# A change to a kernel

A Trainium2 kernel in Tile for eight cores. Each change is traced through the code before it is run; then its result is given, and at the end why.

## The inputs

From the reference program:

~~~python
kernel_name = 'mk_seq_postln_d2_jaxref_r8_543aa2'
~~~

The reference program's inputs, by name, type and shape, before any split over the cores:

~~~text
L0_attn_x: bfloat16 [4, 1024, 128]
L0_attn_Wq: bfloat16 [128, 128]
L0_attn_bq: bfloat16 [128]
L0_attn_Wk: bfloat16 [128, 128]
L0_attn_bk: bfloat16 [128]
L0_attn_Wv: bfloat16 [128, 128]
L0_attn_bv: bfloat16 [128]
L0_attn_Wo: bfloat16 [128, 128]
L0_attn_bo: bfloat16 [128]
L0_ffn_gate_w: bfloat16 [8, 128]
L0_ffn_w1: bfloat16 [8, 128, 448]
L0_ffn_w2: bfloat16 [8, 448, 128]
L0_ffn_w3: bfloat16 [8, 128, 448]
L1_ffn_U1: bfloat16 [128, 32]
L1_ffn_V1: bfloat16 [32, 512]
L1_ffn_b1: bfloat16 [512]
L1_ffn_U2: bfloat16 [512, 32]
L1_ffn_V2: bfloat16 [32, 128]
L1_ffn_b2: bfloat16 [128]
~~~

## The kernel

This version passes the check below.

~~~python
import numpy as np
import concourse.bass as bass
from concourse import mybir
BF = mybir.dt.bfloat16
F32 = mybir.dt.float32
ACT = mybir.ActivationFunctionType
ALU = mybir.AluOpType
AX = mybir.AxisListType
B, S, D = 4, 1024, 128
E, F = 8, 448
CAP = 320
NC = 8
EPS = 1e-5
ISQ = float(1.0 / np.sqrt(128.0))
def input_shard_spec():
    return {}
def kernel(tc, ins, outs):
    nc = tc.nc
    out = outs[0]
    x = ins["L0_attn_x"]
    import ml_dtypes
    cbf = np.zeros((128, 384), dtype=np.float32)
    cbf[:, 0:128] = np.eye(128)
    cbf[:, 128:256] = np.triu(np.ones((128, 128)))
    cbf[:, 256:384] = 1.0
    cbf_dram = nc.inline_tensor(cbf.astype(ml_dtypes.bfloat16), name="consts_bf")
    before = np.zeros((NC, NC), dtype=np.float32)
    for r in range(NC):
        before[r, :r] = 1.0
    before_dram = nc.inline_tensor(before, name="cores_before")
    with tc.manual_schedule(), tc.sbuf_pool(name="cst", bufs=1) as cst, tc.sbuf_pool(
        name="wk", bufs=2
    ) as wk, tc.sbuf_pool(name="moe", bufs=3) as moe, tc.psum_pool(name="ps", bufs=1) as ps:
        def bank(shape, dtype, k, name):
            return ps.tile(shape, dtype, name=name, tag=name, offset=2048 * k)
        pid = nc.sync.partition_id()
        xn = cst.tile([128, B, 8, 128], BF, name="xn")
        xq = cst.tile([128, B, 128], BF, name="xq")
        consts = cst.tile([128, 384], BF, name="consts")
        ident, triu, ones = consts[:, 0:128], consts[:, 128:256], consts[:, 256:384]
        before_sb = cst.tile([128, NC], F32, name="before_sb")
        wq = cst.tile([128, 128], BF, name="wq")
        wkk = cst.tile([128, 128], BF, name="wkk")
        wv = cst.tile([128, 128], BF, name="wv")
        wo = cst.tile([128, 128], BF, name="wo")
        gw = cst.tile([8, 128], BF, name="gw")
        bq = cst.tile([128, 1], BF, name="bq")
        bk = cst.tile([128, 1], BF, name="bk")
        bv = cst.tile([128, 1], BF, name="bv")
        bo = cst.tile([1, 128], BF, name="bo")
        w1 = cst.tile([128, E, F], BF, name="w1")
        w3 = cst.tile([128, E, F], BF, name="w3")
        w2 = cst.tile([128, 28, 128], BF, name="w2")
        w2m = cst.tile([128, E, 128], BF, name="w2m")
        u1 = cst.tile([128, 32], BF, name="u1")
        v1 = cst.tile([32, 512], BF, name="v1")
        u2 = cst.tile([128, 4, 32], BF, name="u2")
        v2 = cst.tile([32, 128], BF, name="v2")
        b1 = cst.tile([128, 4], BF, name="b1")
        b2 = cst.tile([1, 128], BF, name="b2")
        def load_x(eng, b):
            eng.dma_start(out=xn[:, b], in_=x[b].rearrange("(p t) d -> p t d", t=8))
        nc.scalar.dma_start(out=consts[:], in_=cbf_dram[:, :])
        load_x(nc.scalar, 0)
        nc.scalar.dma_start(out=wkk[:], in_=ins["L0_attn_Wk"][:, :])
        nc.scalar.preload_act_table_set("natural_log_exp_and_others")
        nc.sync.dma_start(
            out=xq[:], in_=x[:, bass.ds(pid * 128, 128), :].rearrange("b p d -> p b d")
        )
        nc.sync.dma_start(out=wq[:], in_=ins["L0_attn_Wq"][:, :])
        with nc.allow_non_contiguous_dma("small bias columns"):
            nc.gpsimd.dma_start(out=bk[:], in_=ins["L0_attn_bk"][:].rearrange("(p o) -> p o", o=1))
            nc.gpsimd.dma_start(out=bq[:], in_=ins["L0_attn_bq"][:].rearrange("(p o) -> p o", o=1))
        load_x(nc.sync, 1)
        nc.sync.dma_start(out=wo[:], in_=ins["L0_attn_Wo"][:, :])
        nc.sync.dma_start(out=wv[:], in_=ins["L0_attn_Wv"][:, :])
        load_x(nc.sync, 2)
        load_x(nc.sync, 3)
        posi = cst.tile([128, 8, 128], mybir.dt.int32, name="posi")
        nc.gpsimd.iota(posi[:], pattern=[[1, 8], [8, 128]], base=-S // 2, channel_multiplier=0)
        posv = posi[:].rearrange("p t n -> p (t n)")
        with nc.allow_non_contiguous_dma("small bias columns"):
            nc.gpsimd.dma_start(out=bv[:], in_=ins["L0_attn_bv"][:].rearrange("(p o) -> p o", o=1))
        nc.gpsimd.dma_start(out=bo[:], in_=ins["L0_attn_bo"][:].rearrange("(o d) -> o d", o=1))
        nc.gpsimd.dma_start(out=gw[:], in_=ins["L0_ffn_gate_w"][:, :])
        w1d, w3d = ins["L0_ffn_w1"], ins["L0_ffn_w3"]
        w2f = ins["L0_ffn_w2"][:, :, :].rearrange("e f m -> (e f) m")
        nc.gpsimd.memset(w2m[:], 0.0)
        for h in range(4):
            es = slice(2 * h, 2 * h + 2)
            nc.sync.dma_start(out=w1[:, es], in_=w1d[es].rearrange("e m f -> m e f"))
            nc.sync.dma_start(out=w3[:, es], in_=w3d[es].rearrange("e m f -> m e f"))
            nc.sync.dma_start(
                out=w2[:, 7 * h : 7 * h + 7],
                in_=w2f[896 * h : 896 * (h + 1)].rearrange("(t p) m -> p t m", p=128),
            )
            if h == 0:
                w2d = ins["L0_ffn_w2"][:, :, :].rearrange("(h two) f m -> two f h m", two=2)
                w2mv = w2m[:].rearrange("p (h two) m -> p h two m", two=2)
                nc.sync.dma_start(out=w2mv[0:64, :, 0], in_=w2d[0, 384:448])
                nc.sync.dma_start(out=w2mv[64:128, :, 1], in_=w2d[1, 0:64])
        nc.sync.dma_start(
            out=before_sb[:], in_=before_dram[bass.ds(pid, 1), :].broadcast_to([128, NC])
        )
        nc.sync.dma_start(out=u1[:], in_=ins["L1_ffn_U1"][:, :])
        nc.sync.dma_start(out=v1[:], in_=ins["L1_ffn_V1"][:, :])
        nc.sync.dma_start(out=u2[:], in_=ins["L1_ffn_U2"][:, :].rearrange("(t p) r -> p t r", p=128))
        nc.sync.dma_start(out=v2[:], in_=ins["L1_ffn_V2"][:, :])
        with nc.allow_non_contiguous_dma("small bias columns"):
            nc.sync.dma_start(out=b1[:], in_=ins["L1_ffn_b1"][:].rearrange("(t p) -> p t", p=128))
        nc.sync.dma_start(out=b2[:], in_=ins["L1_ffn_b2"][:].rearrange("(o d) -> o d", o=1))
        warm = cst.tile([128, 512], BF, name="warm")
        nc.vector.memset(warm[:], 0.0)
        eps_t = cst.tile([128, 1], F32, name="eps_t")
        nc.vector.memset(eps_t[:], EPS)
        onesf = cst.tile([33, 512], BF, name="onesf")
        nc.vector.memset(onesf[:], 1.0)
        crow = cst.tile([33, 512], BF, name="crow")
        nc.vector.memset(crow[:], 0.0)
        pos2 = cst.tile([128, S], F32, name="pos2")
        maskb = cst.tile([128, S], F32, name="maskb")
        x1 = cst.tile([128, B, 128], F32, name="x1")
        x1T = cst.tile([128, B, 128], BF, name="x1T")
        x1Tf = cst.tile([128, B, 128], F32, name="x1Tf")
        W12 = cst.tile([128, 512], BF, name="W12")
        W34 = cst.tile([128, 4, 128], BF, name="W34")
        def rstd_of(dst, var, n):
            t = wk.tile([128, n], F32, name="lnv")
            nc.scalar.activation(t[:], var, ACT.Ln, bias=eps_t[:, 0:1])
            nc.scalar.activation(dst, t[:], ACT.Exp, scale=-0.5)
        def dummy(n, k=7):
            d = bank([128, 512], F32, k, "dmy")
            for i in range(n):
                nc.tensor.matmul(d[:], warm[:, 0:128], warm[:], start=True, stop=True)
        T = {}
        def xtrans(b):
            T["xtp", b] = xtp = bank([128, S], BF, 4, f"xtp{b}")
            for t in range(8):
                nc.tensor.transpose(xtp[:, t * 128 : (t + 1) * 128], xn[:, b, t], ident)
        def xcopy(b):
            T["xT", b] = xT = wk.tile([128, S], BF, name="xT", bufs=3)
            nc.vector.tensor_copy(xT[:], T["xtp", b][:])
        def scores(b, h):
            if h == 0:
                T["sp", b] = bank([128, S], F32, 2 * (b % 2), f"sp{b}")
            sp, bs, hs = T["sp", b], slice(b * 128, (b + 1) * 128), slice(h * 512, (h + 1) * 512)
            nc.tensor.matmul(sp[:, hs], crow[:, bs], onesf[:], start=True, stop=False)
            nc.tensor.matmul(sp[:, hs], QT[:, bs], T["xT", b][:, hs], start=False, stop=True)
        def ttr(b):
            T["sm", b] = sm = wk.tile([128, S], F32, name="sm_sb")
            mx = wk.tile([128, 1], F32, name="mx")
            nc.vector.tensor_tensor_reduce(
                sm[:], T["sp", b][:], maskb[:], ISQ, -3.0e38, ALU.mult, ALU.max, accum_out=mx[:]
            )
            T["nmx", b] = nmx = wk.tile([128, 1], F32, name="nmx")
            nc.vector.tensor_scalar(nmx[:], mx[:], -1.0, None, ALU.mult)
        def expo(b):
            T["pr", b] = pr = wk.tile([128, S], BF, name="pr")
            T["sum", b] = ssum = wk.tile([128, 1], F32, name="ssum")
            nc.scalar.activation(pr[:], T["sm", b][:], ACT.Exp, bias=T["nmx", b][:, 0:1], accum_out=ssum[:])
        def ptrans(b):
            T["ptp", b] = ptp = bank([128, S], BF, 5, f"ptp{b}")
            for t in range(8):
                ts = slice(t * 128, (t + 1) * 128)
                nc.tensor.transpose(ptp[:, ts], T["pr", b][:, ts], ident)
        def pcopy(b):
            T["pT", b] = pT = wk.tile([128, S], BF, name="pT")
            if b == 3:
                nc.scalar.copy(pT[:, 0:384], T["ptp", b][:, 0:384])
                nc.vector.tensor_copy(pT[:, 384:1024], T["ptp", b][:, 384:1024])
            else:
                nc.scalar.copy(pT[:], T["ptp", b][:])
        def o1mm(b):
            T["op", b] = op = bank([128, 128], F32, 6, f"op{b}")
            for t in range(8):
                nc.tensor.matmul(
                    op[:], xn[:, b, t], T["pT", b][:, t * 128 : (t + 1) * 128], start=(t == 0), stop=(t == 7)
                )
        def o1copy(b):
            T["o1", b] = o1 = wk.tile([128, 128], BF, name="o1")
            nc.scalar.copy(o1[:], T["op", b][:])
        def ymm(b):
            T["yp", b] = yp = bank([128, 128], F32, 6, f"yp{b}")
            nc.tensor.matmul(yp[:], T["o1", b][:], WT[:], start=True, stop=True)
        def ystat(b):
            rs = wk.tile([128, 1], F32, name="rs")
            nc.vector.reciprocal(rs[:], T["sum", b][:])
            T["y", b] = y = wk.tile([128, 128], F32, name="y")
            nc.vector.scalar_tensor_tensor(y[:], T["yp", b][:], rs[:, 0:1], xb[:, b], ALU.mult, ALU.add)
            st = wk.tile([128, 6], F32, name="st")
            nc.vector.bn_stats(st[:], y[:])
            T["mv", b] = mv = wk.tile([128, 2], F32, name="mv")
            nc.vector.bn_aggr(mv[:], st[:])
        def yrstd(b):
            T["rstd", b] = rstd = wk.tile([128, 1], F32, name="rstd")
            rstd_of(rstd[:], T["mv", b][:, 1:2], 1)
        def apply(b):
            nc.vector.tensor_scalar(
                x1[:, b], T["y", b][:], T["mv", b][:, 0:1], T["rstd", b][:, 0:1], ALU.subtract, ALU.mult
            )
        def x1trans(b):
            T["xt1", b] = xt1 = bank([128, 128], F32, 7, f"xt1{b}")
            nc.tensor.transpose(xt1[:], x1[:, b], identf[:])
        def x1copy(b):
            nc.vector.tensor_copy(x1T[:, b], T["xt1", b][:])
        def x1copyf(b):
            nc.scalar.copy(x1Tf[:, b], T["xt1", b][:])
        dummy(8)
        xtrans(0)
        xcopy(0)
        tpq = bank([128, 512], BF, 5, "tpq")
        for b in range(B):
            nc.tensor.transpose(tpq[:, b * 128 : (b + 1) * 128], xq[:, b], ident)
        xqT = cst.tile([128, 512], BF, name="xqT")
        nc.vector.tensor_copy(xqT[:], tpq[:])
        fp = bank([128, 260], F32, 6, "fp")
        nc.tensor.matmul(fp[:, 0:128], wq[:], wkk[:], start=True, stop=True)
        nc.tensor.matmul(fp[:, 128:129], wkk[:], bq[:], start=True, stop=True)
        nc.tensor.matmul(fp[:, 129:130], wq[:], bk[:], start=True, stop=True)
        nc.tensor.matmul(fp[0:1, 130:131], bk[:], bq[:], start=True, stop=True)
        Aq = cst.tile([128, 128], BF, name="Aq")
        nc.vector.tensor_copy(Aq[:], fp[:, 0:128])
        rcol = cst.tile([128, 1], BF, name="rcol")
        nc.vector.tensor_copy(rcol[:], fp[:, 129:130])
        fcol = cst.tile([128, 1], F32, name="fcol")
        nc.scalar.copy(fcol[:], fp[:, 128:129])
        fbb = cst.tile([1, 1], F32, name="fbb")
        nc.scalar.copy(fbb[:], fp[0:1, 130:131])
        cp = bank([1, 512], F32, 1, "cp")
        nc.tensor.matmul(cp[:], rcol[:], xqT[:], start=True, stop=True)
        qp = bank([128, 512], F32, 0, "qp")
        nc.tensor.matmul(qp[:], Aq[:], xqT[:], start=True, stop=True)
        QT = cst.tile([128, 512], BF, name="QT")
        nc.vector.tensor_scalar(crow[0:1, :], cp[:], fbb[:, 0:1], None, ALU.add)
        cf = cst.tile([1, 512], F32, name="cf")
        nc.scalar.activation(cf[:], cp[:], ACT.Identity, bias=fbb[:, 0:1])
        nc.scalar.activation(QT[:], qp[:], ACT.Identity, bias=fcol[:, 0:1])
        nc.gpsimd.tensor_tensor(crow[32:33, :], cf[:], crow[0:1, :], ALU.subtract)
        nc.vector.scalar_tensor_tensor(pos2[:], posv, -0.5 / (S / 4) ** 2, posv, ALU.mult, ALU.mult)
        nc.scalar.activation(maskb[:], pos2[:], ACT.Exp)
        xtrans(1)
        xcopy(1)
        scores(0, 0)
        scores(0, 1)
        xtrans(2)
        ttr(0)
        xcopy(2)
        scores(1, 0)
        scores(1, 1)
        tpo = bank([128, 136], BF, 7, "tpo")
        nc.tensor.transpose(tpo[:, 0:128], wo[:], ident)
        nc.tensor.transpose(tpo[:, 128:136], gw[:], consts[0:8, 0:8])
        woT = cst.tile([128, 128], BF, name="woT")
        nc.scalar.copy(woT[:], tpo[:, 0:128])
        gT = cst.tile([128, 8], F32, name="gT")
        nc.scalar.copy(gT[:], tpo[:, 128:136])
        expo(0)
        wp = bank([128, 2, 128], F32, 6, "wp")
        nc.tensor.matmul(wp[:, 0], wv[:], woT[:], start=True, stop=True)
        nc.tensor.matmul(wp[:, 1], bv[:, 0:1].broadcast_to([128, 128]), woT[:], start=True, stop=False)
        nc.tensor.matmul(wp[:, 1], onesf[0:1, 0:128], bo[:], start=False, stop=True)
        WT = cst.tile([128, 128], BF, name="WT")
        nc.vector.tensor_copy(WT[:], wp[:, 0])
        bias_s = cst.tile([128, 1, 128], F32, name="bias_s")
        nc.vector.tensor_copy(bias_s[:, 0], wp[:, 1])
        identf = cst.tile([128, 128], F32, name="identf")
        nc.gpsimd.tensor_copy(identf[:], ident)
        xb = cst.tile([128, B, 128], F32, name="xb")
        nc.gpsimd.tensor_tensor(xb[:], xq[:], bias_s[:].broadcast_to([128, B, 128]), ALU.add)
        ttr(1)
        ptrans(0)
        scores(2, 0)
        xtrans(3)
        pcopy(0)
        expo(1)
        o1mm(0)
        scores(2, 1)
        xcopy(3)
        o1copy(0)
        ymm(0)
        ttr(2)
        ptrans(1)
        scores(3, 0)
        pcopy(1)
        ystat(0)
        expo(2)
        yrstd(0)
        o1mm(1)
        scores(3, 1)
        apply(0)
        o1copy(1)
        ymm(1)
        x1trans(0)
        ttr(3)
        ptrans(2)
        pcopy(2)
        x1copy(0)
        ystat(1)
        expo(3)
        yrstd(1)
        o1mm(2)
        apply(1)
        o1copy(2)
        x1copyf(0)
        ymm(2)
        x1trans(1)
        ystat(2)
        ptrans(3)
        x1copy(1)
        pcopy(3)
        yrstd(2)
        apply(2)
        x1copyf(1)
        o1mm(3)
        x1trans(2)
        x1copy(2)
        o1copy(3)
        ymm(3)
        x1copyf(2)
        ystat(3)
        yrstd(3)
        apply(3)
        x1trans(3)
        x1copy(3)
        x1copyf(3)
        selv = None
        R = {}
        def route_logits():
            R["lg"] = lg = bank([128, B, E], F32, 6, "lg")
            for b in range(B):
                nc.tensor.matmul(lg[:, b], x1Tf[:, b], gT[:], start=True, stop=True)
        sel = cst.tile([128, B, E], BF, name="sel")
        selv = sel[:].rearrange("p b e -> p (b e)")
        pe = cst.tile([128, B, E], F32, name="pe")
        tot = cst.tile([128, 32], BF, name="tot")
        cnt = cst.tile([128, 32], F32, name="cnt")
        wgt = cst.tile([128, B, E], F32, name="wgt")
        every = cst.tile([128, NC, 32], BF, name="every")
        tmpc = cst.tile([128, NC, 32], F32, name="tmpc")
        wfin = cst.tile([128, B, E], F32, name="wfin")
        def route_top2():
            lgs = cst.tile([128, B, E], F32, name="lgs")
            nc.vector.tensor_copy(lgs[:], R["lg"][:])
            srt = cst.tile([128, B, E], F32, name="srt")
            for b in range(B):
                nc.vector.max(srt[:, b], lgs[:, b])
            nc.vector.tensor_tensor(sel[:], lgs[:], srt[:, :, 1:2].broadcast_to([128, B, E]), ALU.is_ge)
            nc.vector.tensor_tensor(pe[:], lgs[:], srt[:, :, 0:1].broadcast_to([128, B, E]), ALU.subtract)
        def route_exp():
            nc.scalar.activation(pe[:], pe[:], ACT.Exp)
            nc.scalar.preload_act_table_set("silu_and_others")
        def route_counts():
            R["cps"] = cps = bank([128, 2, 32], F32, 7, "cps")
            nc.tensor.matmul(cps[:, 0], ones, selv, start=True, stop=True)
            nc.tensor.matmul(cps[:, 1], triu, selv, start=True, stop=True)
        def route_tot():
            nc.vector.tensor_copy(tot[:], R["cps"][:, 0])
            nc.vector.tensor_copy(cnt[:], R["cps"][:, 1])
        def route_gather():
            with tc.collective(replica_groups=[list(range(NC))], shared_outs=[every[:]], sems=1) as cc:
                (recv,) = cc.sems
                cc.remote_dma_broadcast_einops(every[:], tot[:], remote_sem=recv, repeat="R p f -> S p R f")
                cc.wait_inc(recv, 16, acquire=[every[:]])
            nc.gpsimd.tensor_tensor(
                tmpc[:], every[:], before_sb[:].rearrange("p (r o) -> p r o", o=1).broadcast_to([128, NC, 32]),
                ALU.mult,
            )
        def route_probs():
            gs = cst.tile([128, B], F32, name="gs")
            nc.vector.tensor_reduce(gs[:], pe[:], AX.X, ALU.add)
            gr = cst.tile([128, B, 1], F32, name="gr")
            nc.vector.reciprocal(gr[:, :, 0], gs[:])
            nc.vector.tensor_tensor(wgt[:], pe[:], sel[:], ALU.mult)
            nc.vector.tensor_tensor(wgt[:], wgt[:], gr[:].broadcast_to([128, B, E]), ALU.mult)
        def route_finish():
            offs = cst.tile([128, 32], F32, name="offs")
            nc.vector.tensor_reduce(offs[:], tmpc[:].rearrange("p r f -> p f r"), AX.X, ALU.add)
            nc.vector.tensor_tensor(cnt[:], offs[:], cnt[:], ALU.add)
            nc.vector.scalar_tensor_tensor(
                wfin[:].rearrange("p b e -> p (b e)"), cnt[:], float(CAP) + 0.5,
                wgt[:].rearrange("p b e -> p (b e)"), ALU.is_lt, ALU.mult,
            )
        def fold_ffn(part):
            if part == 0:
                R["tpu"] = tp = bank([32, 640], BF, 7, "tpu")
                nc.tensor.transpose(tp[:, 0:128], u1[:], ident)
                for t in range(4):
                    nc.tensor.transpose(tp[:, 128 + t * 128 : 256 + t * 128], u2[:, t], ident)
                R["uT"] = uT = cst.tile([32, 640], BF, name="uT")
                nc.scalar.copy(uT[:], tp[:])
            elif part == 1:
                uT = R["uT"]
                wp2 = bank([128, 512], F32, 7, "wp2")
                nc.tensor.matmul(wp2[:], uT[:, 0:128], v1[:], start=True, stop=True)
                nc.scalar.copy(W12[:], wp2[:])
            else:
                uT = R["uT"]
                wp3 = bank([128, 4, 128], F32, 7, "wp3")
                for t in range(4):
                    nc.tensor.matmul(
                        wp3[:, t], uT[:, 128 + t * 128 : 256 + t * 128], v2[:], start=True, stop=True
                    )
                nc.scalar.copy(W34[:], wp3[:])
        acc = cst.tile([128, B, 128], F32, name="acc")
        x1v = x1T[:].rearrange("p b t -> p (b t)")
        g, ys = {}, {}
        steps = [(h, t) for h in range(4) for t in range(7)]
        def up(i):
            h, t = steps[i]
            w1p = w1[:, 2 * h : 2 * h + 2].rearrange("p e f -> p (e f)")
            w3p = w3[:, 2 * h : 2 * h + 2].rearrange("p e f -> p (e f)")
            cs = slice(t * 128, (t + 1) * 128)
            h1 = bank([128, 512], F32, i % 2, f"h1_{i}")
            h3 = bank([128, 512], F32, 2 + i % 3, f"h3_{i}")
            nc.tensor.matmul(h1[:], w1p[:, cs], x1v, start=True, stop=True)
            nc.tensor.matmul(h3[:], w3p[:, cs], x1v, start=True, stop=True)
            s = moe.tile([128, 512], BF, name="s")
            nc.scalar.activation(s[:], h1[:], ACT.Silu)
            T["h3", i], T["s", i] = h3, s
        def gate(i):
            g[i] = gt = moe.tile([128, 512], BF, name="gt", bufs=4)
            nc.vector.tensor_tensor(gt[:], T["h3", i][:], T["s", i][:], ALU.mult)
        def down(i):
            h, t = steps[i]
            for e in range(2):
                if (e == 0 and t > 3) or (e == 1 and t < 3):
                    continue
                first, last = t == 3 * e, t == 3 + 3 * e
                ee = 2 * h + e
                if first:
                    ys[ee] = bank([128, B, 128], F32, 5 + e, f"y{ee}")
                rhs = w2m[:, ee] if t == 3 else w2[:, 7 * h + t]
                for b in range(B):
                    nc.tensor.matmul(
                        ys[ee][:, b], g[i][:, b * 128 : (b + 1) * 128], rhs,
                        start=(first and b == 0), stop=last, skip_group_check=True,
                    )
        def combine(ee):
            y = ys[ee]
            if ee == E - 1:
                for b in range(B):
                    nc.vector.scalar_tensor_tensor(
                        acc[:, b], y[:, b], wfin[:, b, ee : ee + 1], acc[:, b], ALU.mult, ALU.add
                    )
                return
            tm = moe.tile([128, B, 128], F32, name="tm")
            if ee % 2 == 1:
                for b in range(B):
                    nc.scalar.activation(tm[:, b], y[:, b], ACT.Copy, scale=wfin[:, b, ee : ee + 1])
            else:
                nc.vector.tensor_tensor(tm[:], y[:], wfin[:, :, ee : ee + 1].broadcast_to([128, B, 128]), ALU.mult)
            nc.gpsimd.tensor_tensor(acc[:], (x1 if ee == 0 else acc)[:], tm[:], ALU.add)
        route_logits()
        route_top2()
        route_exp()
        for i in range(len(steps) + 2):
            if i < len(steps):
                up(i)
                gate(i)
            if i == 0:
                route_counts()
                route_tot()
                route_gather()
            if i == 1:
                route_probs()
            if i == 5:
                route_finish()
            if i in (9, 10, 11):
                fold_ffn(i - 9)
            if i >= 2:
                down(i - 2)
                h, t = steps[i - 2]
                if t == 3:
                    combine(2 * h)
                if t == 6 and h < 3:
                    combine(2 * h + 1)
            if i == len(steps) - 1:
                nc.scalar.preload_act_table_set("natural_log_exp_and_others")
        combine(7)
        def layernorm(src, dst, name, on_act):
            st = cst.tile([128, 4, 6], F32, name="st" + name)
            mv = cst.tile([128, 4, 2], F32, name="mv" + name)
            for b in range(4):
                nc.vector.bn_stats(st[:, b], src[:, b])
            for b in range(4):
                nc.vector.bn_aggr(mv[:, b], st[:, b])
            rstd = cst.tile([128, 4], F32, name="rs" + name)
            rstd_of(rstd[:], mv[:, :, 1], 4)
            nmr = cst.tile([128, 4], F32, name="nmr" + name)
            nc.vector.scalar_tensor_tensor(nmr[:], mv[:, :, 0], -1.0, rstd[:], ALU.mult, ALU.mult)
            for b in range(4):
                if b >= 4 - on_act:
                    nc.scalar.activation(
                        dst[:, b], src[:, b], ACT.Identity, bias=nmr[:, b : b + 1], scale=rstd[:, b : b + 1]
                    )
                else:
                    nc.vector.tensor_scalar(
                        dst[:, b], src[:, b], mv[:, b, 0:1], rstd[:, b : b + 1], ALU.subtract, ALU.mult
                    )
            return mv, rstd
        x2 = cst.tile([128, B, 128], BF, name="x2")
        mv2, rs2 = layernorm(acc, x2, "a", 2)
        sc = cst.tile([128, 16], F32, name="sc")
        scm = sc[:].rearrange("p (i j) -> p i j", j=4)
        dg = cst.tile([128, 4], F32, name="dg")
        nc.vector.scalar_tensor_tensor(dg[:], mv2[:, :, 1], float(np.sqrt(128.0)), rs2[:], ALU.mult, ALU.mult)
        nc.vector.tensor_tensor(sc[:, 0:16:5], dg[:], rs2[:], ALU.mult)
        for i, j in ((0, 1), (0, 2), (1, 2), (0, 3), (1, 3), (2, 3)):
            junk = wk.tile([128, 128], BF, name="junk")
            nc.vector.tensor_tensor_reduce(
                junk[:], x2[:, i], x2[:, j], ISQ, 0.0, ALU.mult, ALU.add, accum_out=scm[:, i, j : j + 1],
            )
            if i == j - 1:
                nc.gpsimd.tensor_copy(scm[:, j, 0:j], scm[:, 0:j, j])
        smx = cst.tile([128, 4, 1], F32, name="smx")
        nc.vector.tensor_reduce(smx[:, :, 0], scm, AX.X, ALU.max)
        se = cst.tile([128, 16], F32, name="se")
        sem = se[:].rearrange("p (i j) -> p i j", j=4)
        nc.vector.tensor_tensor(sem, scm, smx[:].broadcast_to([128, 4, 4]), ALU.subtract)
        nc.scalar.activation(se[:], se[:], ACT.Exp)
        ss = cst.tile([128, 4], F32, name="ss")
        nc.vector.tensor_reduce(ss[:], sem, AX.X, ALU.add)
        sr = cst.tile([128, 4, 1], F32, name="sr")
        nc.vector.reciprocal(sr[:, :, 0], ss[:])
        sa = cst.tile([128, 4, 4], F32, name="sa")
        nc.vector.tensor_tensor(sa[:], sem, sr[:].broadcast_to([128, 4, 4]), ALU.mult)
        ap = bank([128, B, 128], F32, 5, "ap")
        apv = ap[:].rearrange("p b d -> p (b d)")
        nc.tensor.matmul(apv, ident, x2[:].rearrange("p b d -> p (b d)"), start=True, stop=False)
        aws = []
        for j in range(4):
            aw = wk.tile([128, B, 128], BF, name="aw", bufs=4)
            if j == 3:
                for i in range(4):
                    nc.scalar.activation(aw[:, i], x2[:, j], ACT.Copy, scale=sa[:, i, j : j + 1])
            elif j == 2:
                nc.gpsimd.tensor_tensor(
                    aw[:], x2[:, j : j + 1].broadcast_to([128, B, 128]),
                    sa[:, :, j : j + 1].broadcast_to([128, B, 128]), ALU.mult,
                )
            else:
                for i in range(4):
                    nc.vector.tensor_scalar(aw[:, i], x2[:, j], sa[:, i, j : j + 1], None, ALU.mult)
            aws.append(aw)
        for n, j in enumerate((0, 2, 3, 1)):
            nc.tensor.matmul(apv, ident, aws[j][:].rearrange("p b d -> p (b d)"), start=False, stop=(n == 3))
        x3 = cst.tile([128, B, 128], BF, name="x3")
        layernorm(ap, x3, "b", 1)
        nc.scalar.preload_act_table_set("gelu_apprx_tanh_and_others")
        tp3 = bank([128, 512], BF, 6, "tp3")
        for b in range(B):
            nc.tensor.transpose(tp3[:, b * 128 : (b + 1) * 128], x3[:, b], ident)
        x3T = cst.tile([128, 512], BF, name="x3T")
        nc.vector.tensor_copy(x3T[:], tp3[:])
        yf = bank([128, 4, 128], F32, 4, "yf")
        x3v = x3T[:].rearrange("p (n j) -> p j n", j=4)
        for t in range(4):
            hp = bank([128, 512], F32, t, f"hp{t}")
            nc.tensor.matmul(hp[:], W12[:, t * 128 : (t + 1) * 128], x3T[:], start=True, stop=True)
            T["hT", t] = hT = wk.tile([128, 512], BF, name="hT", bufs=4)
            nc.scalar.activation(hT[:], hp[:], ACT.Gelu_apprx_tanh, bias=b1[:, t : t + 1])
        nc.scalar.preload_act_table_set("natural_log_exp_and_others")
        for j in range(4):
            nc.tensor.matmul(yf[:, j], x3v[:, j], ident, start=(j == 0), stop=False, skip_group_check=True)
            nc.tensor.matmul(yf[:, j], onesf[0:1, 0:128], b2[:], start=False, stop=False, skip_group_check=True)
        for t in range(4):
            hv = T["hT", t][:].rearrange("p (n j) -> p j n", j=4)
            for j in range(4):
                nc.tensor.matmul(yf[:, j], hv[:, j], W34[:, t], start=False, stop=(t == 3), skip_group_check=True)
        fin = cst.tile([128, 4, 128], BF, name="fin")
        layernorm(yf, fin, "c", 2)
        res = cst.tile([128, NC, 512], BF, name="res")
        with tc.collective(replica_groups=[list(range(NC))], shared_outs=[res[:]], sems=1) as cc:
            (recv,) = cc.sems
            cc.remote_dma_broadcast_einops(
                res[:], fin[:].rearrange("p j d -> p (j d)"), remote_sem=recv, repeat="R p f -> S p R f"
            )
            cc.wait_inc(recv, 16, acquire=[res[:]])
        for b in range(B):
            eng = nc.sync if b % 2 == 0 else nc.scalar
            eng.dma_start(
                out=out[b].rearrange("(r q j) d -> q r (j d)", r=NC, j=4),
                in_=res[32 * b : 32 * (b + 1)],
            )
~~~

## The check

Each version is built for the chip and then run in the instruction-level simulator with its race detector on. The run must end, and the outputs must be finite and agree with the reference within bounds. A version can fail by a data race, a semaphore race, a deadlock, NaN or inf, wrong values, a read of memory that it has not written, or a refusal by the build. The simulator fills memory that was never written with NaN and refuses most reads of bytes that still belong to an earlier tile. Tile gives a tile its slot at its first write; tiles of one tag take their slots in the order in which the code first writes them, while other ready work may be reordered; a deadlock over slots is found when the kernel is built.

## Change 1, to the kernel above

~~~diff
--- before.py
+++ after.py
@@ -33,7 +33,6 @@
     ) as wk, tc.sbuf_pool(name="moe", bufs=3) as moe, tc.psum_pool(name="ps", bufs=1) as ps:
         def bank(shape, dtype, k, name):
             return ps.tile(shape, dtype, name=name, tag=name, offset=2048 * k)
-        pid = nc.sync.partition_id()
         xn = cst.tile([128, B, 8, 128], BF, name="xn")
         xq = cst.tile([128, B, 128], BF, name="xq")
         consts = cst.tile([128, 384], BF, name="consts")
@@ -60,14 +59,15 @@
         b2 = cst.tile([1, 128], BF, name="b2")
         def load_x(eng, b):
             eng.dma_start(out=xn[:, b], in_=x[b].rearrange("(p t) d -> p t d", t=8))
-        nc.scalar.dma_start(out=consts[:], in_=cbf_dram[:, :])
-        load_x(nc.scalar, 0)
+        load_x(nc.sync, 0)
+        pid = nc.sync.partition_id()
+        nc.scalar.dma_start(out=consts[:, 0:128], in_=cbf_dram[:, 0:128])
+        nc.scalar.dma_start(out=wq[:], in_=ins["L0_attn_Wq"][:, :])
         nc.scalar.dma_start(out=wkk[:], in_=ins["L0_attn_Wk"][:, :])
         nc.scalar.preload_act_table_set("natural_log_exp_and_others")
         nc.sync.dma_start(
             out=xq[:], in_=x[:, bass.ds(pid * 128, 128), :].rearrange("b p d -> p b d")
         )
-        nc.sync.dma_start(out=wq[:], in_=ins["L0_attn_Wq"][:, :])
         with nc.allow_non_contiguous_dma("small bias columns"):
             nc.gpsimd.dma_start(out=bk[:], in_=ins["L0_attn_bk"][:].rearrange("(p o) -> p o", o=1))
             nc.gpsimd.dma_start(out=bq[:], in_=ins["L0_attn_bq"][:].rearrange("(p o) -> p o", o=1))
@@ -76,6 +76,7 @@
         nc.sync.dma_start(out=wv[:], in_=ins["L0_attn_Wv"][:, :])
         load_x(nc.sync, 2)
         load_x(nc.sync, 3)
+        nc.sync.dma_start(out=consts[:, 128:384], in_=cbf_dram[:, 128:384])
         posi = cst.tile([128, 8, 128], mybir.dt.int32, name="posi")
         nc.gpsimd.iota(posi[:], pattern=[[1, 8], [8, 128]], base=-S // 2, channel_multiplier=0)
         posv = posi[:].rearrange("p t n -> p (t n)")
@@ -113,12 +114,12 @@
         nc.vector.memset(warm[:], 0.0)
         eps_t = cst.tile([128, 1], F32, name="eps_t")
         nc.vector.memset(eps_t[:], EPS)
-        onesf = cst.tile([33, 512], BF, name="onesf")
+        onesf = cst.tile([1, 128], BF, name="onesf")
         nc.vector.memset(onesf[:], 1.0)
-        crow = cst.tile([33, 512], BF, name="crow")
-        nc.vector.memset(crow[:], 0.0)
         pos2 = cst.tile([128, S], F32, name="pos2")
+        nc.vector.scalar_tensor_tensor(pos2[:], posv, -0.5 / (S / 4) ** 2, posv, ALU.mult, ALU.mult)
         maskb = cst.tile([128, S], F32, name="maskb")
+        nc.scalar.activation(maskb[:], pos2[:], ACT.Exp)
         x1 = cst.tile([128, B, 128], F32, name="x1")
         x1T = cst.tile([128, B, 128], BF, name="x1T")
         x1Tf = cst.tile([128, B, 128], F32, name="x1Tf")
@@ -144,8 +145,8 @@
             if h == 0:
                 T["sp", b] = bank([128, S], F32, 2 * (b % 2), f"sp{b}")
             sp, bs, hs = T["sp", b], slice(b * 128, (b + 1) * 128), slice(h * 512, (h + 1) * 512)
-            nc.tensor.matmul(sp[:, hs], crow[:, bs], onesf[:], start=True, stop=False)
-            nc.tensor.matmul(sp[:, hs], QT[:, bs], T["xT", b][:, hs], start=False, stop=True)
+            nc.tensor.matmul(sp[:, hs], QT[:, bs], T["xT", b][:, hs], start=True, stop=False)
+            nc.tensor.matmul(sp[:, hs], qT[:, bs], bk[:, 0:1].broadcast_to([128, 512]), start=False, stop=True)
         def ttr(b):
             T["sm", b] = sm = wk.tile([128, S], F32, name="sm_sb")
             mx = wk.tile([128, 1], F32, name="mx")
@@ -178,7 +179,7 @@
                 )
         def o1copy(b):
             T["o1", b] = o1 = wk.tile([128, 128], BF, name="o1")
-            nc.scalar.copy(o1[:], T["op", b][:])
+            nc.vector.tensor_copy(o1[:], T["op", b][:])
         def ymm(b):
             T["yp", b] = yp = bank([128, 128], F32, 6, f"yp{b}")
             nc.tensor.matmul(yp[:], T["o1", b][:], WT[:], start=True, stop=True)
@@ -194,54 +195,53 @@
         def yrstd(b):
             T["rstd", b] = rstd = wk.tile([128, 1], F32, name="rstd")
             rstd_of(rstd[:], T["mv", b][:, 1:2], 1)
-        def apply(b):
-            nc.vector.tensor_scalar(
+        def apply(b, eng=nc.vector):
+            eng.tensor_scalar(
                 x1[:, b], T["y", b][:], T["mv", b][:, 0:1], T["rstd", b][:, 0:1], ALU.subtract, ALU.mult
             )
         def x1trans(b):
             T["xt1", b] = xt1 = bank([128, 128], F32, 7, f"xt1{b}")
             nc.tensor.transpose(xt1[:], x1[:, b], identf[:])
         def x1copy(b):
-            nc.vector.tensor_copy(x1T[:, b], T["xt1", b][:])
+            eng = nc.vector.tensor_copy if b == 3 else nc.scalar.copy
+            eng(x1T[:, b], T["xt1", b][:])
         def x1copyf(b):
             nc.scalar.copy(x1Tf[:, b], T["xt1", b][:])
-        dummy(8)
+        dummy(6)
         xtrans(0)
         xcopy(0)
-        tpq = bank([128, 512], BF, 5, "tpq")
+        tpq = bank([128, 640], BF, 5, "tpq")
+        nc.tensor.transpose(tpq[:, 512:640], wq[:], ident)
+        fp = bank([128, 129], F32, 6, "fp")
+        nc.tensor.matmul(fp[:, 0:128], wq[:], wkk[:], start=True, stop=True)
+        nc.tensor.matmul(fp[:, 128:129], wkk[:], bq[:], start=True, stop=True)
+        dummy(1)
         for b in range(B):
             nc.tensor.transpose(tpq[:, b * 128 : (b + 1) * 128], xq[:, b], ident)
         xqT = cst.tile([128, 512], BF, name="xqT")
-        nc.vector.tensor_copy(xqT[:], tpq[:])
-        fp = bank([128, 260], F32, 6, "fp")
-        nc.tensor.matmul(fp[:, 0:128], wq[:], wkk[:], start=True, stop=True)
-        nc.tensor.matmul(fp[:, 128:129], wkk[:], bq[:], start=True, stop=True)
-        nc.tensor.matmul(fp[:, 129:130], wq[:], bk[:], start=True, stop=True)
-        nc.tensor.matmul(fp[0:1, 130:131], bk[:], bq[:], start=True, stop=True)
+        wqT = cst.tile([128, 128], BF, name="wqT")
+        nc.scalar.copy(wqT[:], tpq[:, 512:640])
         Aq = cst.tile([128, 128], BF, name="Aq")
+        fcol = cst.tile([128, 1], F32, name="fcol")
         nc.vector.tensor_copy(Aq[:], fp[:, 0:128])
-        rcol = cst.tile([128, 1], BF, name="rcol")
-        nc.vector.tensor_copy(rcol[:], fp[:, 129:130])
-        fcol = cst.tile([128, 1], F32, name="fcol")
+        nc.vector.tensor_copy(xqT[:], tpq[:, 0:512])
         nc.scalar.copy(fcol[:], fp[:, 128:129])
-        fbb = cst.tile([1, 1], F32, name="fbb")
-        nc.scalar.copy(fbb[:], fp[0:1, 130:131])
-        cp = bank([1, 512], F32, 1, "cp")
-        nc.tensor.matmul(cp[:], rcol[:], xqT[:], start=True, stop=True)
-        qp = bank([128, 512], F32, 0, "qp")
+        qp = bank([128, 512], F32, 2, "qp")
         nc.tensor.matmul(qp[:], Aq[:], xqT[:], start=True, stop=True)
+        cp = bank([128, 512], F32, 3, "cp")
+        nc.tensor.matmul(cp[:], wqT[:], xqT[:], start=True, stop=True)
         QT = cst.tile([128, 512], BF, name="QT")
-        nc.vector.tensor_scalar(crow[0:1, :], cp[:], fbb[:, 0:1], None, ALU.add)
-        cf = cst.tile([1, 512], F32, name="cf")
-        nc.scalar.activation(cf[:], cp[:], ACT.Identity, bias=fbb[:, 0:1])
-        nc.scalar.activation(QT[:], qp[:], ACT.Identity, bias=fcol[:, 0:1])
-        nc.gpsimd.tensor_tensor(crow[32:33, :], cf[:], crow[0:1, :], ALU.subtract)
-        nc.vector.scalar_tensor_tensor(pos2[:], posv, -0.5 / (S / 4) ** 2, posv, ALU.mult, ALU.mult)
-        nc.scalar.activation(maskb[:], pos2[:], ACT.Exp)
+        qT = cst.tile([128, 512], BF, name="qT")
+        nc.scalar.activation(QT[:, 0:128], qp[:, 0:128], ACT.Identity, bias=fcol[:, 0:1])
+        bqf = cst.tile([128, 1], F32, name="bqf")
+        nc.gpsimd.tensor_copy(bqf[:], bq[:])
+        nc.vector.tensor_scalar(qT[:, 0:128], cp[:, 0:128], bqf[:, 0:1], None, ALU.add)
         xtrans(1)
-        xcopy(1)
         scores(0, 0)
         scores(0, 1)
+        nc.scalar.activation(QT[:, 128:512], qp[:, 128:512], ACT.Identity, bias=fcol[:, 0:1])
+        xcopy(1)
+        nc.vector.tensor_scalar(qT[:, 128:512], cp[:, 128:512], bqf[:, 0:1], None, ALU.add)
         xtrans(2)
         ttr(0)
         xcopy(2)
@@ -254,11 +254,11 @@
         nc.scalar.copy(woT[:], tpo[:, 0:128])
         gT = cst.tile([128, 8], F32, name="gT")
         nc.scalar.copy(gT[:], tpo[:, 128:136])
-        expo(0)
         wp = bank([128, 2, 128], F32, 6, "wp")
         nc.tensor.matmul(wp[:, 0], wv[:], woT[:], start=True, stop=True)
         nc.tensor.matmul(wp[:, 1], bv[:, 0:1].broadcast_to([128, 128]), woT[:], start=True, stop=False)
-        nc.tensor.matmul(wp[:, 1], onesf[0:1, 0:128], bo[:], start=False, stop=True)
+        nc.tensor.matmul(wp[:, 1], onesf[:], bo[:], start=False, stop=True)
+        expo(0)
         WT = cst.tile([128, 128], BF, name="WT")
         nc.vector.tensor_copy(WT[:], wp[:, 0])
         bias_s = cst.tile([128, 1, 128], F32, name="bias_s")
@@ -274,55 +274,53 @@
         pcopy(0)
         expo(1)
         o1mm(0)
+        o1copy(0)
         scores(2, 1)
         xcopy(3)
-        o1copy(0)
         ymm(0)
+        ystat(0)
         ttr(2)
         ptrans(1)
         scores(3, 0)
         pcopy(1)
-        ystat(0)
+        yrstd(0)
+        apply(0, nc.gpsimd)
         expo(2)
-        yrstd(0)
         o1mm(1)
+        o1copy(1)
         scores(3, 1)
-        apply(0)
-        o1copy(1)
+        x1trans(0)
+        x1copy(0)
+        x1copyf(0)
         ymm(1)
-        x1trans(0)
+        ystat(1)
         ttr(3)
         ptrans(2)
         pcopy(2)
-        x1copy(0)
-        ystat(1)
+        yrstd(1)
+        apply(1, nc.gpsimd)
         expo(3)
-        yrstd(1)
         o1mm(2)
-        apply(1)
         o1copy(2)
-        x1copyf(0)
         ymm(2)
         x1trans(1)
         ystat(2)
+        yrstd(2)
         ptrans(3)
+        pcopy(3)
         x1copy(1)
-        pcopy(3)
-        yrstd(2)
         apply(2)
-        x1copyf(1)
         o1mm(3)
+        o1copy(3)
         x1trans(2)
+        ymm(3)
         x1copy(2)
-        o1copy(3)
-        ymm(3)
-        x1copyf(2)
         ystat(3)
         yrstd(3)
+        nc.scalar.preload_act_table_set("silu_and_others")
+        x1copyf(1)
+        x1copyf(2)
         apply(3)
-        x1trans(3)
-        x1copy(3)
-        x1copyf(3)
         selv = None
         R = {}
         def route_logits():
@@ -347,8 +345,8 @@
             nc.vector.tensor_tensor(sel[:], lgs[:], srt[:, :, 1:2].broadcast_to([128, B, E]), ALU.is_ge)
             nc.vector.tensor_tensor(pe[:], lgs[:], srt[:, :, 0:1].broadcast_to([128, B, E]), ALU.subtract)
         def route_exp():
-            nc.scalar.activation(pe[:], pe[:], ACT.Exp)
-            nc.scalar.preload_act_table_set("silu_and_others")
+            R["th"] = th = cst.tile([128, B, E], F32, name="th")
+            nc.scalar.activation(th[:], pe[:], ACT.Tanh, scale=0.5)
         def route_counts():
             R["cps"] = cps = bank([128, 2, 32], F32, 7, "cps")
             nc.tensor.matmul(cps[:, 0], ones, selv, start=True, stop=True)
@@ -366,6 +364,10 @@
                 ALU.mult,
             )
         def route_probs():
+            th = R["th"]
+            nc.vector.tensor_scalar(pe[:], th[:], -1.0, 1.0, ALU.mult, ALU.add)
+            nc.vector.reciprocal(pe[:], pe[:])
+            nc.vector.scalar_tensor_tensor(pe[:], th[:], 1.0, pe[:], ALU.add, ALU.mult)
             gs = cst.tile([128, B], F32, name="gs")
             nc.vector.tensor_reduce(gs[:], pe[:], AX.X, ALU.add)
             gr = cst.tile([128, B, 1], F32, name="gr")
@@ -405,18 +407,19 @@
         x1v = x1T[:].rearrange("p b t -> p (b t)")
         g, ys = {}, {}
         steps = [(h, t) for h in range(4) for t in range(7)]
-        def up(i):
+        def up_mm(i, b0=0, b1=4):
             h, t = steps[i]
             w1p = w1[:, 2 * h : 2 * h + 2].rearrange("p e f -> p (e f)")
             w3p = w3[:, 2 * h : 2 * h + 2].rearrange("p e f -> p (e f)")
-            cs = slice(t * 128, (t + 1) * 128)
-            h1 = bank([128, 512], F32, i % 2, f"h1_{i}")
-            h3 = bank([128, 512], F32, 2 + i % 3, f"h3_{i}")
-            nc.tensor.matmul(h1[:], w1p[:, cs], x1v, start=True, stop=True)
-            nc.tensor.matmul(h3[:], w3p[:, cs], x1v, start=True, stop=True)
-            s = moe.tile([128, 512], BF, name="s")
-            nc.scalar.activation(s[:], h1[:], ACT.Silu)
-            T["h3", i], T["s", i] = h3, s
+            cs, bs = slice(t * 128, (t + 1) * 128), slice(b0 * 128, b1 * 128)
+            if b0 == 0:
+                T["h1", i] = bank([128, 512], F32, i % 2, f"h1_{i}")
+                T["h3", i] = bank([128, 512], F32, 2 + i % 3, f"h3_{i}")
+            for h_, w in ((T["h1", i], w1p), (T["h3", i], w3p)):
+                nc.tensor.matmul(h_[:, bs], w[:, cs], x1v[:, bs], start=True, stop=True, skip_group_check=True)
+        def silu(i):
+            T["s", i] = s = moe.tile([128, 512], BF, name="s")
+            nc.scalar.activation(s[:], T["h1", i][:], ACT.Silu)
         def gate(i):
             g[i] = gt = moe.tile([128, 512], BF, name="gt", bufs=4)
             nc.vector.tensor_tensor(gt[:], T["h3", i][:], T["s", i][:], ALU.mult)
@@ -437,46 +440,67 @@
                     )
         def combine(ee):
             y = ys[ee]
-            if ee == E - 1:
-                for b in range(B):
-                    nc.vector.scalar_tensor_tensor(
-                        acc[:, b], y[:, b], wfin[:, b, ee : ee + 1], acc[:, b], ALU.mult, ALU.add
-                    )
-                return
             tm = moe.tile([128, B, 128], F32, name="tm")
+            def add():
+                nc.gpsimd.tensor_tensor(acc[:], (x1 if ee == 0 else acc)[:], tm[:], ALU.add)
+            def piece(bs):
+                def run():
+                    for b in bs:
+                        nc.scalar.activation(tm[:, b], y[:, b], ACT.Copy, scale=wfin[:, b, ee : ee + 1])
+                return run
             if ee % 2 == 1:
-                for b in range(B):
-                    nc.scalar.activation(tm[:, b], y[:, b], ACT.Copy, scale=wfin[:, b, ee : ee + 1])
-            else:
-                nc.vector.tensor_tensor(tm[:], y[:], wfin[:, :, ee : ee + 1].broadcast_to([128, B, 128]), ALU.mult)
-            nc.gpsimd.tensor_tensor(acc[:], (x1 if ee == 0 else acc)[:], tm[:], ALU.add)
-        route_logits()
-        route_top2()
-        route_exp()
-        for i in range(len(steps) + 2):
-            if i < len(steps):
-                up(i)
-                gate(i)
-            if i == 0:
+                return [piece((0, 1)), piece((2, 3)), add]
+            nc.vector.tensor_tensor(tm[:], y[:], wfin[:, :, ee : ee + 1].broadcast_to([128, B, 128]), ALU.mult)
+            add()
+            return []
+        up_mm(0, 0, 3)
+        up_mm(1, 0, 3)
+        x1trans(3)
+        x1copy(3)
+        x1copyf(3)
+        later = []
+        n = len(steps)
+        for i in range(n + 2):
+            if i < n:
+                up_mm(i, 3 if i < 2 else 0)
+            if i == 1:
+                route_logits()
+                route_top2()
+                route_exp()
+            if i < n:
+                silu(i)
+            if i == 1:
                 route_counts()
                 route_tot()
                 route_gather()
-            if i == 1:
+                gate(0)
+                gate(1)
                 route_probs()
-            if i == 5:
+            elif 1 < i < n:
+                gate(i)
+            if i == 6:
                 route_finish()
             if i in (9, 10, 11):
                 fold_ffn(i - 9)
+            if i == n - 1:
+                nc.scalar.preload_act_table_set("natural_log_exp_and_others")
+            if later:
+                later.pop(0)()
             if i >= 2:
                 down(i - 2)
                 h, t = steps[i - 2]
                 if t == 3:
-                    combine(2 * h)
+                    if h == 0:
+                        first = lambda: combine(0)
+                        later += [lambda: None, lambda: later.extend(combine(0))]
+                    else:
+                        later += combine(2 * h)
                 if t == 6 and h < 3:
-                    combine(2 * h + 1)
-            if i == len(steps) - 1:
-                nc.scalar.preload_act_table_set("natural_log_exp_and_others")
-        combine(7)
+                    later += combine(2 * h + 1)
+        for b in range(B):
+            nc.vector.scalar_tensor_tensor(
+                acc[:, b], ys[7][:, b], wfin[:, b, 7:8], acc[:, b], ALU.mult, ALU.add
+            )
         def layernorm(src, dst, name, on_act):
             st = cst.tile([128, 4, 6], F32, name="st" + name)
             mv = cst.tile([128, 4, 2], F32, name="mv" + name)
~~~

### Trace

1. Hunks in order.
- `pid` moves behind `load_x(nc.sync, 0)`. `consts` loads in two parts, with columns 128:384 late on sync. `wq` moves to the scalar queue.
- `onesf` shrinks to [1,128]. `crow` goes. `pos2` and `maskb` are computed early.
- `scores` uses `QT`, `qT` and a broadcast `bk`. `o1copy` moves to vector. `apply` takes an engine. `x1copy` runs on scalar unless b is 3.
- The opening: `dummy(6)` and `dummy(1)` in bank 7, `tpq` of 640 columns in bank 5, `fp` in 6, `qp` in 2, `cp` in 3.
- The attention sequence is reordered: `x1copyf`, `x1copy`, `apply` and `ystat` move. The silu table preload moves before routing.
- Routing uses Tanh. `up` splits into `up_mm` and `silu`. `combine` becomes deferred pieces through `later`.

2. Is every part of `consts` written before use? `ident` is columns 0:128 and `consts[0:8, 0:8]` lies inside them, both covered by the first DMA. `triu` and `ones` are first read in `route_counts`, after `nc.sync.dma_start(out=consts[:, 128:384]`. `posi` is filled by the iota before `pos2` reads `posv`. `onesf[:]` is [1,128] against `bo` [1,128], which gives 128 partitions in `wp[:, 1]`, as needed.

3. Is the score algebra the same? The old terms were QT·x plus a row constant from `rcol` and `fbb`. The new second term is (wqT·xq + bq)·bk, whose expansion is wq·bk against x, plus bk·bq. It is equal. `qT` is [128,512] and is sliced by `bs`. The moving operand is `bk` broadcast to [128,512]. `bqf` is written on GpSimd from SBUF, so no PSUM is touched there.

4. Banks 2 and 3: `qp` and `cp` are read up to `QT[:, 128:512]` and `qT[:, 128:512]`, both written in the code before `scores(1, 0)` first writes `sp1` at offset 4096. `sp0` has banks 0 and 1. The slots turn over in code order. `tpq` is 640 × 2 = 1280 bytes, inside one bank.

5. Bank 6: `op0` → `o1copy(0)` → `yp0` → `ystat(0)` → `op1`. The new sequence writes `ystat(0)` before `o1mm(1)`, `ystat(1)` before `o1mm(2)`, and `ystat(2)` before `o1mm(3)`. Each read stands before the next tenant. `lg` follows `ystat(3)`. `apply(0, nc.gpsimd)` reads `y`, `mv` and `rstd`, all SBUF, so the rule that GpSimd has no PSUM access is kept.

6. Bank 7 holds every `xt1` tile: `bank([128, 128], F32, 7, f"xt1{b}")`. The names differ, but the offset is 14336 for each, so all four share bytes. Two readers exist per tile, `x1copy(b)` and `x1copyf(b)`.
- b = 0: `x1trans(0)`, `x1copy(0)`, `x1copyf(0)`, and later `x1trans(1)`. Both reads precede the next writer.
- b = 1: `x1trans(1)`, `ystat(2)`, `yrstd(2)`, `ptrans(3)`, `pcopy(3)`, `x1copy(1)`, `apply(2)`, `o1mm(3)`, `o1copy(3)`, `x1trans(2)`. The `x1copyf(1)` that formerly stood before `o1mm(3)` is gone from here. It now stands after `yrstd(3)` and the preload.
- So the first write of `xt12` comes in the code before the last read of `xt11`.

7. Can the late read still be reached? `x1trans(2)` is the first write of `xt12` and needs bank 7, so it needs the release of `xt11`, which waits for all its accessors, `x1copyf(1)` included. `x1copyf(1)` is `nc.scalar.copy`. Ahead of it on scalar stand:
- `x1copy(2)`, also scalar now because b is not 3, which reads `xt12` and so waits for `x1trans(2)`;
- `yrstd(3)`, whose `mv` comes from `ystat(3)`, which reads `yp3` from `ymm(3)`, written behind `x1trans(2)` on TensorE.

The PSUM page of the Trainium skill states that the ScalarE queue is strict FIFO and that matmuls start and complete in program order. The cycle is `x1trans(2)` → release of `xt11` → `x1copyf(1)` → `x1copy(2)` → `x1trans(2)`. There is a second cycle through `ymm(3)` and `yrstd(3)`.

8. Could reordering open it? `x1copyf(1)` depends on data only from `x1trans(1)`, so it is ready work. A scheduler free to lift it over `x1copy(2)` would clear bank 7. But the body lies in `tc.manual_schedule()`, whose name says that the written order stands. The printed lines do not show its implementation. If instead the slot were handed over without waiting, `x1copyf(1)` would read bytes that belong to `xt12`, which is another failure.

9. Remaining places. `x1trans(3)` follows `x1copyf(2)` in the code, so the later bank 7 turnovers are orderly. `up_mm(0, 0, 3)` writes columns 0:384 and `up_mm(0, 3)` writes 384:512 of the same tile. The second `start=True` clears bits, not data, so the first part survives. `silu(0)` comes after both.

10. The deferred combine: step 3 finishes at i = 5, which appends a no-op and a lambda. i = 6 runs `route_finish` and pops the no-op. i = 7 runs `combine(0)`. `y2` first writes bank 5 at i = 9. `combine(1)` is queued at i = 8, its pieces run at 9 and 10, the add at 11, and `y3` takes bank 6 at i = 12. `combine(5)` is queued at i = 22 and runs at 23 to 25. `combine(6)` runs at 26. The list is empty by the end.

11. Tanh: (1+t)/(1−t) with t = tanh(x/2) equals exp(x). Since x is at most 0, the denominator lies between 1 and 2, so no infinity arises. Whether the silu set contains tanh, the Trainium skill does not say; it does say that the back end places a load before an activation that needs one.

12. Weighing: the opening, scores, routing and expert loop trace cleanly. The bank 7 order around `x1copyf(1)` is a slot cycle in the written order, met when the schedule is built. The forecast is a deadlock, with a read of another tile's bytes as the lesser alternative. A pass would need reordering that lifts `x1copyf(1)` ahead of `x1copy(2)`.

Verdict before the run: it deadlocks (chance of passing: 10 in 100).

### Result

The version deadlocked.

~~~text
concourse.bass_interp.DeadlockException: Deadlock detected!
Tile xt12_483 (needed by I-484, InstMatmult from kernel.py::204) is waiting for a slot of tag 'xt12' (without tag= or offset=, a tile's tag is its name) of pool 'ps' (bufs=1); live tiles on the bytes of that tag's free slots: xt11_444.
If tiles on the same bytes must be live at the same time, give one of them other bytes, for example with offset= or a larger ring window.
Core 0, ins I-486, InstMatmult from kernel.py::185 deadlocked waiting for instruction I-484, InstMatmult from kernel.py::204 to start in instruction I-486
Core 0, ins I-487, InstTensorCopy from kernel.py::207 deadlocked waiting for instruction I-484, InstMatmult from kernel.py::204 to complete in instruction I-487
Core 0, ins I-491, InstTensorScalarPtr from kernel.py::190 deadlocked waiting for instruction I-486, InstMatmult from kernel.py::185 to complete in instruction I-491
Core 0, ins I-493, InstBNStats from kernel.py::192 deadlocked waiting for instruction I-491, InstTensorScalarPtr from kernel.py::190 to complete in instruction I-493
Core 0, ins I-495, InstBNStatsAggregate from kernel.py::194 deadlocked waiting for instruction I-493, InstBNStats from kernel.py::192 to complete in instruction I-495
Core 0, ins I-498, InstActivation from kernel.py::130 deadlocked waiting for instruction I-495, InstBNStatsAggregate from kernel.py::194 to complete in instruction I-498
Core 0, ins I-498, InstActivation from kernel.py::130 deadlocked waiting for instruction I-487, InstTensorCopy from kernel.py::207 to start in instruction I-498
Core 0, ins I-499, InstActivation from kernel.py::131 deadlocked waiting for instruction I-498, InstActivation from kernel.py::130 to complete in instruction I-499
Core 0, ins I-500, InstLoadActFuncSet from kernel.py::320 deadlocked waiting for instruction I-499, InstActivation from kernel.py::131 to start in instruction I-500
Core 0, ins I-501, InstTensorCopy from kernel.py::209 deadlocked waiting fo
~~~

## Trying a fix

Steps 6 and 7 found it: I-484 is `x1trans(2)`, kept from tile `xt12_483` by live `xt11_444`; I-487 is `x1copy(2)`, I-486 `ymm(3)`. A repair must put `x1copyf(1)` ahead of `x1trans(2)` in the scalar order. The message is cut after I-501.

~~~diff
--- before.py
+++ after.py
@@ -310,4 +310,5 @@
         pcopy(3)
         x1copy(1)
+        x1copyf(1)
         apply(2)
         o1mm(3)
@@ -319,5 +320,4 @@
         yrstd(3)
         nc.scalar.preload_act_table_set("silu_and_others")
-        x1copyf(1)
         x1copyf(2)
         apply(3)
~~~

Both readers of `xt11` now stand before `x1trans(2)` and need only `x1trans(1)`, so bank 7 is released. `x1copyf(2)` can stay late, since `xt13` is first written after it. No bytes are added. The `wk` rings, the other bank turnovers and the deferred combines trace cleanly. The deadlock could have hidden a fault in the partial `up_mm` writes, in routing by Tanh or in its rounding; that is the remaining risk. Chance of passing: 87 in 100.

The patched version passed the check.

The pass confirms that restoring `x1copyf(1)` cures the deadlock and that nothing hidden behind it fails the check; the patched version was not run on a chip. It gives up only the late place of that copy. "A repair must put `x1copyf(1)` ahead of `x1trans(2)` in the scalar order" is too strong: `x1trans(2)` runs on TensorE, and by the code ahead of `x1copy(2)`, or `xt11` at bank 4, would also do.

## Why change 1 failed

The rule comes from the message: a tile waits while a live tile holds its bytes, whatever its tag. The four `xt1` tiles have different tags but one offset, 2048 × 7 = 14336. Before the change both readers of `xt11` stood ahead of `x1trans(2)`, and `x1copy` was on Vector for every b, so no copy queued before `x1copyf(1)` on Scalar waited for `xt12`.

On a chip. The build stops while the instructions are being ordered, so no program exists and nothing reaches a chip.

The trace in hindsight. Steps 6 and 7 decided it and hold: one bank for all four `xt1` tiles, the missing early `x1copyf(1)`, and both cycles, which the message follows as far as I-501, a copy of `x1copyf`, where it is cut; that this is `x1copyf(1)` and the missing reader of `xt11` is read from the code and borne out by the patch.

Step 8 rested on a guess from the name of `tc.manual_schedule()`. The first result settles it for these lines: Scalar kept the written order and `x1copyf(1)` was not lifted. The slot was also waited for rather than handed over, so the alternative, a read of bytes that belong to `xt12`, did not occur.

What steps 2 to 5 and 9 to 11 cleared was not tested in the simulator by the failing run. The patched version differs only in the place of `x1copyf(1)`, and it passed.

To carry over. When a reader of a PSUM tile is moved later or to another engine in a hand-ordered Tile kernel, find the next tile on any of the same bytes, even under another name, and check that no instruction queued ahead of the moved reader needs that tile's first write, directly or through a chain.
